# A change to a kernel

A Trainium2 kernel in raw Bass. Each change is traced through the code before it is run; then its result is given, and at the end why.

## The inputs

From the reference program:

~~~python
kernel_name = 'mk_perceiver_d2_seqx_r4_09e98b'
~~~

The reference program's inputs, by name, type and shape:

~~~text
x: float32 [8, 64, 256]
ctx_1024: float32 [8, 1024, 256]
fside_Bx16xSxS2_0: float32 [8, 16, 64, 1024]
L0_xattn_Wq: float32 [256, 256]
L0_xattn_Wk: float32 [256, 256]
L0_xattn_Wv: float32 [256, 256]
L0_xattn_Wo: float32 [256, 256]
L0_xattn_W1: float32 [1024, 256]
L0_xattn_b1: float32 [1024]
L0_xattn_W2: float32 [256, 1024]
L0_xattn_b2: float32 [256]
L0_xattn_g1: float32 [256]
L0_xattn_be1: float32 [256]
L0_xattn_g2: float32 [256]
L0_xattn_be2: float32 [256]
L0_attn_Ww: float32 [256, 256]
L0_attn_Wr: float32 [256, 256]
L0_attn_decay: float32 [4]
L0_attn_log_alpha: float32 [4]
L0_ffn_Wg: float32 [8, 256, 1024]
L0_ffn_Wu: float32 [8, 256, 1024]
L0_ffn_Wd: float32 [8, 1024, 256]
L1_xattn_Wq: float32 [256, 1024]
L1_xattn_Wkv: float32 [256, 2048]
L1_xattn_Wout: float32 [1024, 256]
L1_xattn_bout: float32 [256]
L1_attn_W_qkv: float32 [768, 256]
L1_attn_W_proj: float32 [256, 256]
L1_attn_b_proj: float32 [256]
L1_attn_ln_gamma: float32 [256]
L1_attn_ln_beta: float32 [256]
L1_attn_spatial_centers: float32 [256, 2]
L1_ffn_Wr: float32 [8, 256]
L1_ffn_br: float32 [8]
L1_ffn_W1: float32 [8, 1024, 256]
L1_ffn_b1: float32 [8, 1024]
L1_ffn_W2: float32 [8, 256, 1024]
L1_ffn_b2: float32 [8, 256]
~~~

## The kernel

This version passes the check below. Parts that the changes do not touch are left out, as marked.

~~~python
import numpy as np
import concourse.bass as bass
from concourse import mybir
from concourse.alu_op_type import AluOpType as ALU
F32 = mybir.dt.float32
F32R = mybir.dt.float32r
ACT = mybir.ActivationFunctionType
AX = mybir.AxisListType
P = 128
B, S, D = 8, 64, 256
TOK = B * S
NT = TOK // P
KC = D // P
KEYS = 1024
KT = KEYS // P
H, DK = 16, 16
FF, FC = 1024, 8
NEXP = 8
BLK = 64
OVER = TOK // BLK - 1
PAIRS = NEXP // 2 + (OVER + 1) // 2
ROW1 = KC * FF + FC * D + FC
# ... lines 23 to 30 stand in the diff
    p = np.arange(P)[:, None]
    c = np.arange(P)[None, :]
    c8 = np.arange(8)[None, :]
    i, j = np.arange(S)[None, :], p % S
    parts = {
        "ident": (p == c),
        "head8": (p // DK == c8),
# ... lines 38 to 44 stand in the diff
        "first": np.broadcast_to(8.0 - c8, (P, 8)),
        "ones": np.ones((P, P)),
        "earlier": (p < c),
        "column": np.broadcast_to(np.arange(2 * P), (P, 2 * P)),
        "row": p,
        "base": np.broadcast_to(BLK * c8, (P, NEXP)),
        "full": np.broadcast_to(BLK * np.arange(1, OVER + 1), (P, OVER)),
        "before": np.broadcast_to((BLK * (c8.T > c8)).reshape(1, -1), (P, NEXP * NEXP)),
        "upto": np.broadcast_to((BLK * (c8.T >= c8)).reshape(1, -1), (P, NEXP * NEXP)),
        "block": np.broadcast_to(BLK * np.arange(OVER), (P, OVER)),
# ... lines 55 to 59 left out
    at, where, cols = 0, {}, []
    for name, a in parts.items():
        a = np.asarray(a, np.float32)
        where[name] = (at, at + a.shape[1])
# ... lines 64 to 80 left out
class Chain:
    def __init__(self, eng, sem):
        self.eng, self.sem, self.base, self.n = eng, sem, 0, 0
    def add(self, ins):
        self.n += 1
        return ins.then_inc(self.sem, 1)
    def sync(self):
        self.eng.wait_ge(self.sem, self.base + self.n)
    def step(self, ins):
        self.add(ins)
        self.sync()
    def enter(self, i, per):
        self.before, self.per = self.base + self.n, per
        self.base, self.n = i * per + self.before, 0
    def leave(self, times):
        assert self.n == self.per, self.n
        self.base, self.n = self.before + times * self.per, 0
def perceiver(nc, A, out):
    sems = {}
    def sem(name):
        if name not in sems:
            sems[name] = nc.alloc_semaphore(name)
        return sems[name]
# ... lines 104 to 106 left out
    x_tok = sb("x_tok", NT, D)
# ... lines 108 to 111 left out
    tmp_tok = sb("tmp_tok", NT, D)
    xnT = sb("xnT", KC, TOK)
    aT_at = nc.sbuf_base
    aT = sb("aT", KC, TOK)
# ... lines 116 to 125 left out
    PS = nc.alloc_psum_tensor("PS", [P, 8, 512], F32)
    def C(name):
        a, b = CONST_AT[name]
        return consts[:, a:b]
    class Carve:
        def __init__(self, at=0):
# ... lines 132 to 150 left out
    def bank(n, k=1):
        return PS[:, n:n + k, :].rearrange("p a b -> p (a b)")
    def bcast(ap, axis, shape):
        return ap.unsqueeze(axis).to_broadcast([ap.shape[0], *shape])
    def settle(eng):
        eng.sem_inc(sem("waited"), 1)
# ... lines 157 to 167 left out
    ca.at = after_w
# ... lines 169 to 187 left out
    MT, IT, T, TT, X = (cb(MH, NT, S) for _ in range(5))
    CT = [None] + [cb(MH, NT, S) for _ in range(1, LEVELS)]
    vb, vnew = cb(NT, D), cb(NT, D)
    rkT, wkT = cb(KC, TOK), cb(KC, B, S)
    ssq, rinvB = cb(NT * MH), cb(NT * MH)
    cc = Carve(cb.at)
    CW = 6 * P
    stage = [cc(FC, CW) for _ in range(2)]
    cc = Carve(0)
    w_h, w_l = carve_r(cc, "w_h", 4, CW), carve_r(cc, "w_l", 4, CW)
    h_h, h_l = carve_r(cc, "h_h", 4, TOK), carve_r(cc, "h_l", 4, TOK)
# ... lines 199 to 217 stand in the diff
    PT = ce(NT, H // 2, P)
    mxe = ce(NT, H)
    Ze = hT_flat.rearrange("p (t h k) -> p t h k", t=NT, h=H)
    rie = tmp_tok[:].rearrange("p a b -> p (a b)").rearrange("p (k n) -> p k n", k=KC)
# ... lines 222 to 235 left out
    wrt, b2f = cf(KC, NEXP), cf(D)
# ... lines 237 to 258 left out
    def ln_stats(dve, ch, src, tiles):
        for t in tiles:
            ch.add(dve.bn_stats(stats[:, t, :], src[:, t, :]))
    def ln_dve(dve, ch, k, src, dst, signal=None):
# ... lines 263 to 275 left out
    def ln_act(act, k):
        act.wait_ge(sem("ln_var"), NT * k + 1)
        act.activation(std, mv[:, :, 1], ACT.Sqrt, bias=eps).then_inc(sem("ln_std"), 1)
# ... lines 279 to 286 left out
    def warm(pe, b, n):
        for _ in range(n):
            pe.matmul(PS[:, b, 0:D], C("ident"), consts[:, 0:D], start=True, stop=True)
    def tr_dve(dve, k, dst, b0=0, affine=None):
        dve.wait_ge(sem("tr_ps"), 2 * k - 1)
        if affine:
            dve.tensor_scalar(dst[:, 0], bank(b0), cols[:, 0:1], cols[:, 2:3], ALU.mult,
                              ALU.add).then_inc(sem("tr_sb"), 1)
        else:
            dve.tensor_copy(dst[:, 0], bank(b0)).then_inc(sem("tr_sb"), 1)
    def tr_act(act, k, dst, b0=0, affine=None):
        act.wait_ge(sem("tr_ps"), 2 * k)
        if affine:
            act.activation(dst[:, 1], bank(b0 + 1), ACT.Identity, scale=cols[:, 1:2],
                           bias=cols[:, 3:4]).then_inc(sem("tr_sb"), 1)
        else:
            act.copy(dst[:, 1], bank(b0 + 1)).then_inc(sem("tr_sb"), 1)
    def split_act(act, k, b0=0):
        act.wait_ge(sem("tr_ps"), 2 * k)
        for kc in range(KC):
            act.copy(xnT_h[:, kc], bank(b0 + kc)).then_inc(sem("tr_h"), 1)
    def split_dve(dve, n, b0=0):
        for kc in range(KC):
            dve.wait_ge(sem("tr_h"), 2 * n + kc - 1)
            dve.tensor_tensor(xnT_l[:, kc], bank(b0 + kc), wide(xnT_h[:, kc]), ALU.subtract)\
               .then_inc(sem("tr_l"), 1)
    def mm3(pe, out, a, b, start=True, stop=True):
        pe.matmul(out, a[0], b[0], start=start, stop=False)
        pe.matmul(out, a[0], b[1], start=False, stop=False)
        return pe.matmul(out, a[1], b[0], start=False, stop=stop)
# ... lines 317 to 325 left out
    def two(ap, i):
        return ap[:, 2 * i:2 * i + 2, :].rearrange("p a b -> p (a b)")
    def vec(i):
        return bcast(vecs[:, i, :], 1, (2, D))
    def pair(ap, i):
# ... lines 331 to 333 left out
    with nc.Block() as block:
        @block.sync
        def _(sp):
            sp.dma_start(x_tok[:], A["x"].rearrange("(t p) d -> p t d", p=P)).then_inc(sem("in_x"), 16)
            sp.dma_start(consts[:], A["consts"]).then_inc(sem("in_const"), 16)
            def w_in(dst, src, s):
                sp.dma_start(dst, src.rearrange("(k p) n -> p k n", p=P)).then_inc(sem(s), 16)
# ... lines 341 to 343 left out
            def context_in(b, first=False):
                if not first:
                    sp.wait_ge(sem("a_cl"), b * 2)
# ... lines 347 to 349 left out
            def bias_in(b, u, first=False):
                if not first:
                    for g in range(2):
                        sp.wait_ge(sem(f"a_tps{g}"), b * 8 + u - 7)
# ... lines 354 to 369 left out
            sp.wait_ge(sem("a_wkv"), 1)
            w_in(wo0, A["wo0"], "in_wo0")
            sp.wait_ge(sem("a_ot"), 2 * B + 1)
            w_in(w1_0, A["w1_0"], "in_w12")
            w_in(w2_0, A["w2_0"], "in_w12")
# ... lines 375 to 422 stand in the diff
        @block.gpsimd
        def _(pool):
            def context(b, i, first=False):
                pool.wait_ge(sem("a_ctx_in"), b * 16 + 16)
                if not first:
                    pool.wait_ge(sem("a_vps"), b * 4 - 4)
                    settle(pool)
                for ki in range(KC):
                    pool.tensor_copy(ctx_h[i][:, ki], ctxT0[:, ki]).then_inc(sem("a_ch"), 1)
                context_low(b, i)
            def context_low(b, i):
                for ki in range(KC):
                    pool.wait_ge(sem("a_ch"), b * 2 + ki + 1)
# ... lines 436 to 454 left out
            pool.dma_start(cols[:], A["cols"]).then_inc(sem("in_vecs"), 16)
            pool.dma_start(vecs[:], A["vecs"].partition_broadcast(P)).then_inc(sem("in_vecs"), 16)
            def masked(name):
                return bcast(C(name), 1, (NT, S))
            for h in range(MH):
                pool.wait_ge(sem("b_t"), h + 1)
                pool.tensor_tensor(TT[:, h], MT[:, h], masked("up0"), ALU.mult).then_inc(sem("b_pool"), 1)
                pool.wait_ge(sem("b_pool"), 2 * h + 1)
                pool.tensor_tensor(TT[:, h], masked("pick64"), TT[:, h], ALU.subtract).then_inc(sem("b_pool"), 1)
            for k in range(2, LEVELS):
                for h in range(MH):
                    pool.tensor_tensor(CT[k][:, h], MT[:, h], masked(f"up{k}"), ALU.mult)\
                        .then_inc(sem("b_pool"), 1)
            for h in range(MH):
# ... lines 469 to 488 stand in the diff
                for n, v in enumerate((V_LNG, V_LNB, V_BPROJ)):
                    if n == 0:
                        pool.wait_ge(sem("e_y"), 1)
                    else:
                        pool.wait_ge(sem("e_yown"), 4 * i + n)
                    pool.tensor_tensor(pair(y_tok, i), pair(y_tok, i), vec(v), ALU.mult if n == 0 else ALU.add)\
                        .then_inc(sem("e_yown"), 1)
                pool.wait_ge(sem("e_yown"), 4 * i + 3)
                pool.tensor_tensor(pair(x_tok, i), pair(x_tok, i), pair(y_tok, i), ALU.add)\
                    .then_inc(sem("e_yown"), 1)
            pool.wait_ge(sem("f_routed"), 4)
            for o in range(OVER):
                pool.wait_ge(sem("f_dn"), o // 2 + 1)
                pool.indirect_dma_start(wblk[o], None, A["wf"],
                                        bass.IndirectOffsetOnAxis(ap=rows[:, o:o + 1], axis=0))\
# ... lines 504 to 512 stand in the diff
            pe.wait_ge(sem("in_wq0"), 16)
            pe.wait_ge(sem("tr_sb"), 2)
            for mo in range(KC):
                for ki in range(KC):
                    last = pe.matmul(bank(2 + mo), wq0[:, ki, mo * P:(mo + 1) * P], xnT[:, ki],
                                     start=ki == 0, stop=ki == KC - 1)
# ... lines 519 to 558 left out
            def scores(b, i, q, half, first=False):
                pe.wait_ge(sem("a_kl"), b * 4 + 2 * q + half + 1)
                if q == 0 and half == 0:
                    pe.wait_ge(sem("a_qz"), b * 2 + 2)
                if not first:
                    pe.wait_ge(sem("a_z"), b * 16 + q * 8 + half * 4)
                c = slice(half * 512, (half + 1) * 512)
                for n, (part, k) in enumerate(((qz_h, kT_h), (qz_h, kT_l), (qz_l, kT_h))):
                    for j in range(4):
                        r = slice(32 * j, 32 * j + 32)
                        last = pe.matmul(bank(j), part[i][r, q].rearrange("p a b -> p (a b)"), k[r, q, c],
                                         start=n == 0, stop=n == 2)
                        if n == 2:
                            last.then_inc(sem("a_s"), 1)
# ... lines 573 to 580 left out
            def weighted(b, kc):
                if kc == 0:
                    pe.wait_ge(sem("a_vev"), b * 4 + 4)
                for g in range(2):
                    pe.wait_ge(sem(f"a_tev{g}"), b * 8 + 4 * kc + 4)
                pe.wait_ge(sem("a_ot"), b * 2 + kc + 1)
# ... lines 587 to 591 left out
                pe.wait_ge(sem("a_rl"), b * 2 + kc + 1)
# ... lines 593 to 651 left out
            tok_mm(pe, aT, wo0, 0, sem("a2_o"))
# ... lines 653 to 729 left out
            tr_pe(pe, 5, tmp_tok, 0)
            pe.wait_ge(sem("tr_sb"), 10)
            tok_mm(pe, aT, wr, 2, sem("b_out"))
            warm(pe, 7, 6)
            tr_pe(pe, 6, xn_tok)
            warm(pe, 7, 4)
# ... lines 736 to 745 stand in the diff
                    pe.wait_ge(sem("c_wl"), i * 16 + s + 17)
                    pe.wait_ge(sem("c_hd"), i * 16 + s + 1)
                    for at, b0, name in ((0, 0, "c_g"), (2, 2, "c_u")):
                        for ki in range(KC):
                            w = slice((at + ki) * P, (at + ki + 1) * P)
                            last = mm3(pe, bank(b0 + s % 2), (w_h[:, s % 4, w], w_l[:, s % 4, w]),
                                       (xnT_h[:, ki], xnT_l[:, ki]), ki == 0, ki == KC - 1)
# ... lines 753 to 756 left out
                        down(i - 1, s + 14)
            experts(0, first=True)
            with pe.Fori(1, NEXP // 2) as i:
# ... lines 760 to 765 stand in the diff
            pe.wait_ge(sem("tr_sb"), 12)
            pe.wait_ge(sem("in_wq1"), 16)
            def q_mm(c):
                if c >= 2:
                    pe.wait_ge(sem("d_qs"), c - 1)
                for ki in range(KC):
                    last = pe.matmul(bank(c % 2), wq1[:, ki, c * P:(c + 1) * P], xnT[:, ki],
                                     start=ki == 0, stop=ki == KC - 1)
# ... lines 774 to 776 left out
            for c in range(FC):
                if c + 1 < FC:
                    q_mm(c + 1)
                pe.wait_ge(sem("d_qs"), c + 1)
                for dc in range(KC):
                    for h2 in range(2):
                        if c:
                            pe.wait_ge(sem(f"d_ue{dc}"), 2 * (c - 1) + h2 + 1)
# ... lines 785 to 833 stand in the diff
                for ki in range(KC):
# ... lines 835 to 841 stand in the diff
            warm(pe, 7, 6)
            tr_pe(pe, 8, xn_tok)
            warm(pe, 2, 2)
            pe.wait_ge(sem("tr_sb"), 14)
            pe.wait_ge(sem("in_wqkv"), 32)
            for kc in range(KC):
                for qk in range(2):
                    for ki in range(KC):
                        w = slice(qk * D + kc * P, qk * D + (kc + 1) * P)
# ... lines 851 to 862 left out
            def scores(t):
                for kc in range(KC):
                    for b2 in range(2):
                        tk = slice((2 * t + b2) * S, (2 * t + b2 + 1) * S)
                        for j in range(4):
                            r, c = slice(32 * j, 32 * j + 32), (t % 2) * D + kc * P
                            last = pe.matmul(PS[64 * b2:64 * b2 + 64, 4 * (1 - t // 2) + j, c:c + P],
                                             qTe[r, kc, tk], kz[r, kc, :, tk], start=True, stop=True)
                last.then_inc(sem("e_s"), 1)
# ... lines 872 to 929 left out
            pe.wait_ge(sem("in_wrt"), 32)
# ... lines 931 to 1000 left out
            for p in range(PAIRS):
                blocks = [e for e in (p % 4 * 2, p % 4 * 2 + 1) if p < 4 or e < OVER]
                up(p, blocks)
                if p == 0:
                    pe.wait_ge(sem("f_routed"), 3)
                    pe.matmul(bank(4), C("ones"), placed.rearrange("p a b -> p (a b)"), start=True, stop=True)\
# ... lines 1007 to 1009 left out
                if p % 2 and p < PAIRS - 1:
                    gather(p // 2 + 1)
                down(p, blocks)
# ... lines 1013 to 1019 stand in the diff
                act.copy(ctx_h[0][:, ki], ctxT0[:, ki]).then_inc(sem("a_ch"), 1)
            tr_act(act, 1, xnT)
            act.wait_ge(sem("in_wkv0"), 32)
            act.copy(wk_h[:], wk0).then_inc(sem("a_wkvh"), 1)
            act.copy(wv_h[:], wv0).then_inc(sem("a_wkvh"), 1)
            context(0)
            context(1)
            for mo in range(KC):
                act.wait_ge(sem("a_qps"), mo + 1)
                act.mul(qT0[:, mo], bank(2 + mo), DK ** -0.5).then_inc(sem("a_qsb"), 1)
            for mo in range(KC):
                act.wait_ge(sem("a_qsb"), mo + 1)
                act.copy(q_h[:, mo], qT0[:, mo]).then_inc(sem("a_qh"), 1)
# ... lines 1033 to 1042 left out
            def exps(b, u):
                act.wait_ge(sem("a_z"), b * 16 + u // 4 * 8 + u % 4 + 5)
                act.activation(ring[:, u, :], ring[:, u, :], ACT.Exp, bias=nmax0[:, 1, u:u + 1], scale=-1.0,
                               accum_out=rsum0[:, u:u + 1]).then_inc(sem("a_exp"), 1)
# ... lines 1047 to 1092 left out
            act.activation(ed, dec, ACT.Exp, scale=-1.0).then_inc(sem("b_functions"), 1)
            act.wait_ge(sem("b_arguments"), 1)
            act.activation(lg, small[:, 56:60], ACT.Ln).then_inc(sem("b_functions"), 1)
            act.activation(alpha, lal, ACT.Exp).then_inc(sem("b_functions"), 1)
# ... lines 1097 to 1111 left out
            for i in range(2):
                act.wait_ge(sem("b_v"), i + 1)
                act.copy(two(vb, i), bank(2 + i)).then_inc(sem("b_copied"), 1)
# ... lines 1115 to 1122 left out
            for k in range(1, LEVELS):
                for h in range(MH):
                    act.wait_ge(sem("b_x"), 4 * (k - 1) + h + 1)
                    act.copy(X[:, h].rearrange("p a b -> p (a b)"), PS[:, h, 0:NT * S]).then_inc(sem("b_xsb"), 1)
            for i in range(2):
                act.wait_ge(sem("b_vn"), i + 1)
                act.copy(two(vnew, i), bank(4 + i)).then_inc(sem("b_vnsb"), 1)
            tr_act(act, 5, aT)
            ln_act(act, 5)
            def weights(i, s):
                if s % 8 == 0:
                    act.wait_ge(sem(f"c_w{s // 8 % 2}"), (i + s // 16) * 16 + 16)
                act.wait_ge(sem("c_dn"), i * 16 + s + 1)
                act.copy(w_h[:, s % 4, :], stage[s // 8 % 2][:, s % 8, :]).then_inc(sem("c_wh"), 1)
            def experts(i, last_two=False):
                for s in range(16):
# ... lines 1139 to 1143 left out
                    act.wait_ge(sem("c_dn"), i * 16 + s + 1)
                    act.copy(h_h[:, s % 4, :], hm[:, s % 2, :]).then_inc(sem("c_hh"), 1)
            weights(0, 0)
            weights(0, 1)
            split_act(act, 6)
# ... lines 1149 to 1154 stand in the diff
                act.wait_ge(sem("d_q"), c + 1)
                if c >= 2:
                    act.wait_ge(sem("d_u0"), 2 * (c - 1))
                    act.wait_ge(sem("d_u1"), 2 * (c - 1))
                act.mul(qs1[:, c % 2, :], bank(c % 2), XD ** -0.5).then_inc(sem("d_qs"), 1)
            queries(0)
            for c in range(FC):
                if c + 1 < FC:
# ... lines 1163 to 1196 stand in the diff
            ln_act(act, 7)
            tr_act(act, 8, xnT)
            ln_act(act, 8)
            half2 = C("half2")
# ... lines 1201 to 1213 left out
            def exps(t):
                act.wait_ge(sem("e_z"), t + 1)
                z = Ze[:, t].rearrange("p a b -> p (a b)")
                act.activation(z, z, ACT.Exp).then_inc(sem("e_e"), 1)
# ... lines 1218 to 1230 left out
            act.copy(PT[:, 3, 0:4, :].rearrange("p a b -> p (a b)"), bank(6)).then_inc(sem("e_te3"), 1)
            ln_act(act, 9)
            tr_act(act, 9, xnT)
            act.copy(xn_h, xn_tok[:]).then_inc(sem("f_xnh"), 1)
            act.wait_ge(sem("f_count"), 2)
            act.copy(ohT8[0:NEXP], PS[0:NEXP, 3, :]).then_inc(sem("f_turned"), 1)
            def tokens(g):
                act.wait_ge(sem("f_x"), g + 1)
                act.copy(xg.rearrange("p a b -> p (a b)"), bank(0)).then_inc(sem("f_xg"), 1)
            tokens(0)
            for p in range(PAIRS):
# ... lines 1242 to 1244 left out
                for c in range(4):
                    for n, e in enumerate(blocks):
                        at = n * 4 * BLK + c * BLK
                        act.activation(hb[:, c, n * BLK:(n + 1) * BLK], PS[:, 1, at:at + BLK], ACT.Relu,
                                       bias=bf1[e][:, c:c + 1]).then_inc(sem("f_ha"), 1)
                if p == 0:
                    act.wait_ge(sem("f_place"), 1)
                    act.copy(placeT, bank(4)).then_inc(sem("f_turned"), 1)
                if p % 2 and p < PAIRS - 1:
                    tokens(p // 2 + 1)
                act.wait_ge(sem("f_dn"), p + 1)
                act.copy(yb_h[:], PS[:, 5, 0:D]).then_inc(sem("f_yh"), 1)
        @block.vector
# ... lines 1258 to 1265 stand in the diff
            dve.memset(eps, EPS).then_inc(sem("ln_var"), 1)
            dve.wait_ge(sem("in_x"), 16)
            ln_stats(dve, ch, x_tok, range(NT))
            ln_dve(dve, ch, 1, x_tok, xn_tok, sem("tr_src"))
            tr_dve(dve, 1, xnT)
            def key(b, n):
                c = slice((n % 2) * 512, (n % 2 + 1) * 512)
                dve.wait_ge(sem("a_kh"), b * 4 + n + 1)
                dve.tensor_tensor(kT_l[:, n // 2, c], bank(tile_bank("K", n)), wide(kT_h[:, n // 2, c]),
                                  ALU.subtract).then_inc(sem("a_kl"), 1)
# ... lines 1276 to 1280 left out
            def inverse(b, kc):
                dve.wait_ge(sem("a_exp"), b * 8 + 4 * kc + 4)
                ch.step(dve.reciprocal(rinv0, rsum0[:, 4 * kc:4 * kc + 4]))
                dve.tensor_tensor(rdiag, bcast(rinv0, 2, (4, 32)), bcast(C("pair32"), 1, (4, 32)),
                                  ALU.mult).then_inc(sem("a_rl"), 1)
            def outputs(b, kc):
                dve.wait_ge(sem("a_pv"), b * 2 + kc + 1)
# ... lines 1288 to 1292 left out
            def scores(b, q, half, js, settled):
                for j in js:
                    u, c = 4 * q + j, slice(half * 512, (half + 1) * 512)
                    dve.wait_ge(sem("a_s"), b * 16 + q * 8 + half * 4 + j + 1)
                    if half == 0:
                        dve.wait_ge(sem(f"a_bias_in{u}"), b * 16 + 16)
                    else:
                        dve.wait_ge(sem("a_z"), b * 16 + q * 8 + j + 1)
                    if not settled:
                        settle(dve)
                    dve.tensor_tensor_reduce(out=ring[:, u, c], in0=bank(j), in1=ring[:, u, c], scale=-1.0,
                                             scalar=nmax0[:, 0, u:u + 1] if half else 3e38, op0=ALU.add,
                                             op1=ALU.min, accum_out=nmax0[:, half, u:u + 1])\
                        .then_inc(sem("a_z"), 1)
# ... lines 1307 to 1343 left out
            dve.tensor_tensor(wk_l[:], wk0, wide(wk_h[:]), ALU.subtract).then_inc(sem("a_wkv"), 1)
            dve.tensor_tensor(wv_l[:], wv0, wide(wv_h[:]), ALU.subtract).then_inc(sem("a_wkv"), 1)
            for mo in range(KC):
                dve.wait_ge(sem("a_qh"), mo + 1)
# ... lines 1348 to 1372 left out
            ln_dve(dve, ch, 2, y_tok, tmp_tok, sem("tr_src"))
# ... lines 1374 to 1401 left out
            dve.sem_inc(sem("x_tok"), 1)
            ln_stats(dve, ch, x_tok, range(NT))
            ln_dve(dve, ch, 4, x_tok, xn_tok, sem("tr_src"))
# ... lines 1405 to 1408 left out
            dve.reduce_sum(ssq, heads(tmp_tok), axis=AX.X).then_inc(sem("b_arguments"), 1)
# ... lines 1410 to 1420 left out
            for h in range(MH):
# ... lines 1422 to 1424 left out
                dve.tensor_tensor(T[:, h], tiles(C("pick64")), T[:, h], ALU.subtract).then_inc(sem("b_t"), 1)
                dve.tensor_tensor(CT[1][:, h], MT[:, h], tiles(C("up1")), ALU.mult).then_inc(sem("b_ct"), 1)
            for k in range(1, LEVELS):
                for h in range(MH):
# ... lines 1429 to 1434 left out
                    dve.tensor_tensor(T[:, h], T[:, h], blocks(4 + h), ALU.subtract).then_inc(sem("b_t"), 1)
# ... lines 1436 to 1449 left out
            dve.sem_inc(sem("x_tok"), 1)
            ln_dve(dve, ch, 5, x_tok, xn_tok, sem("tr_src"))
            def weights(i, s):
                dve.wait_ge(sem("c_wh"), i * 16 + s + 1)
                dve.tensor_tensor(w_l[:, s % 4, :], stage[s // 8 % 2][:, s % 8, :], wide(w_h[:, s % 4, :]),
                                  ALU.subtract).then_inc(sem("c_wl"), 1)
            def experts(i, last_two=False):
                for s in range(16):
# ... lines 1458 to 1464 left out
                    dve.tensor_tensor(h_l[:, s % 4, :], hm[:, s % 2, :], wide(h_h[:, s % 4, :]), ALU.subtract)\
                       .then_inc(sem("c_hl"), 1)
            weights(0, 0)
            weights(0, 1)
            split_dve(dve, 1)
            with dve.Fori(0, NEXP // 2 - 1) as i:
# ... lines 1471 to 1531 stand in the diff
                dve.wait_ge(sem("d_out"), i + 1)
                ch.step(dve.tensor_tensor(two(x_tok, i), bank(2 + i), two(x_tok, i), ALU.add))
                ln_stats(dve, ch, x_tok, (2 * i, 2 * i + 1))
            ch.sync()
            dve.sem_inc(sem("x_tok"), 1)
            ln_dve(dve, ch, 7, x_tok, xn_tok, sem("tr_src"))
            tr_dve(dve, 8, xnT)
            ln_stats(dve, ch, xn_tok, range(NT))
            ln_dve(dve, ch, 8, xn_tok, y_tok).then_inc(sem("e_y"), 1)
            dve.wait_ge(sem("e_qk"), 2)
            dve.tensor_tensor(kz[:, 0], bcast(bank(5), 1, (2, TOK)), bcast(C("half2"), 2, (2, TOK)),
                              ALU.mult).then_inc(sem("e_ksb"), 1)
# ... lines 1544 to 1548 left out
            def scores(t):
                s4 = PS[:, 4 * (1 - t // 2):4 * (1 - t // 2) + 4, (t % 2) * D:(t % 2 + 1) * D]\
                    .rearrange("p j (c k) -> p j c k", k=S)
                m4 = mxe[:, t].rearrange("p (j c) -> p j c", j=4)
                dve.wait_ge(sem("e_s"), 2 * (t // 2) + 2)
                ch.step(dve.reduce_max(m4, s4, axis=AX.X))
                dve.tensor_tensor(Ze[:, t].rearrange("p (j c) k -> p j c k", j=4), s4, bcast(m4, 3, (4, 4, S)),
                                  ALU.subtract).then_inc(sem("e_z"), 1)
            def output(n):
                tk = slice(n * D, (n + 1) * D)
                dve.wait_ge(sem("e_o"), 2 * n + 2)
                num, total = (PS[:, 2 * n + i, :].rearrange("p (k c) -> p k c", k=KC) for i in range(2))
                ch.step(dve.reciprocal(rie[:, :, tk], total))
                dve.tensor_tensor(aT[:, :, tk], num, rie[:, :, tk], ALU.mult).then_inc(sem("e_a"), 1)
# ... lines 1563 to 1574 left out
            dve.sem_inc(sem("x_tok"), 1)
            ln_dve(dve, ch, 9, x_tok, xn_tok, sem("tr_src"))
# ... lines 1577 to 1585 left out
            dve.tensor_tensor(oh8, eq8, bcast(top, 2, (NT, NEXP)), ALU.is_equal).then_inc(sem("f_routed"), 1)
# ... lines 1587 to 1590 left out
            dve.tensor_tensor(xn_l, xn_tok[:], wide(xn_h), ALU.subtract).then_inc(sem("f_routed"), 1)
# ... lines 1592 to 1608 left out
            ch.step(dve.tensor_tensor(starts3, bcast(blocks8, 1, (NEXP, NEXP)), square(C("before")), ALU.mult))
# ... lines 1610 to 1616 left out
            dve.tensor_tensor(placed, bcast(C("ident"), 1, (NT, P)), bcast(place, 2, (NT, P)), ALU.mult)\
# ... lines 1618 to 1626 left out
            for p in range(PAIRS):
# ... lines 1628 to 1630 left out
                for c in range(4, FC):
                    for n, e in enumerate(blocks):
                        at = n * 4 * BLK + (c - 4) * BLK
                        dve.tensor_scalar(hb[:, c, n * BLK:(n + 1) * BLK], PS[:, 2, at:at + BLK],
                                          bf1[e][:, c:c + 1], 0.0, ALU.add, ALU.max).then_inc(sem("f_hd"), 1)
# ... lines 1636 to 1643 left out
                dve.tensor_tensor(yb_l[:], PS[:, 5, 0:D], wide(yb_h[:]), ALU.subtract).then_inc(sem("f_yl"), 1)
# ... lines 1645 to 1648 left out
            dve.sem_inc(sem("x_tok"), 1)
def kernel(**inputs):
# ... lines 1651 to 1654 left out
    ctx = a["ctx_1024"]
    cols = np.concatenate([
        a["L0_xattn_g1"].reshape(KC, P).T, a["L0_xattn_be1"].reshape(KC, P).T,
        a["L0_xattn_b1"].reshape(FC, P).T,
        np.broadcast_to(a["L0_attn_decay"], (P, MH)), np.broadcast_to(a["L0_attn_log_alpha"], (P, MH))], 1)
    vecs = np.zeros((NVEC, D), np.float32)
    for i, k in enumerate(["L0_xattn_b2", "L0_xattn_g2", "L0_xattn_be2", "L1_xattn_bout", "L1_attn_b_proj",
                           "L1_attn_ln_gamma", "L1_attn_ln_beta"]):
        vecs[i] = a[k]
    vecs[V_RBR, :NEXP] = a["L1_ffn_br"]
# ... lines 1665 to 1671 stand in the diff
            [a[k].reshape(NEXP, KC, P, FC, P).transpose(0, 2, 3, 1, 4).reshape(NEXP, P, FC, KC * P)
             for k in ("L0_ffn_Wg", "L0_ffn_Wu")]
            + [a["L0_ffn_Wd"].reshape(NEXP, FC, P, D).transpose(0, 2, 1, 3)], 3),
        "wq1": a["L1_xattn_Wq"], "wkT1": a["L1_xattn_Wkv"][:, :XH * XD].T, "wv1": a["L1_xattn_Wkv"][:, XH * XD:],
        "wo1": a["L1_xattn_Wout"], "wqkv": t("L1_attn_W_qkv"), "wproj": t("L1_attn_W_proj"),
        "wrt": t("L1_ffn_Wr"), "b2f": a["L1_ffn_b2"],
        "wf": np.concatenate(
            [a["L1_ffn_W1"].reshape(NEXP, FF, KC, P).transpose(0, 3, 2, 1).reshape(NEXP * P, KC * FF),
             a["L1_ffn_W2"].reshape(NEXP, D, FC, P).transpose(0, 3, 2, 1).reshape(NEXP * P, FC * D),
# ... lines 1681 to 1684 left out
    A, sent = {}, {}
    for k, v in arrays.items():
        v = np.ascontiguousarray(v)
        sent[f"in_{k}"] = v
        A[k] = nc.dram_tensor(f"in_{k}", v.shape, mybir.dt.from_np(v.dtype), kind="ExternalInput").ap()
# ... lines 1690 to 1693 left out
~~~

## The check

Each version is built for the chip and then run in the instruction-level simulator with its race detector on. The run must end, and the outputs must be finite and agree with the reference within bounds. A version can fail by a data race, a semaphore race, a deadlock, NaN or inf, wrong values, a read of memory that it has not written, or a refusal by the build. The simulator fills memory that was never written with NaN and refuses most reads of bytes that still belong to an earlier tile. The race detector takes semaphore waits and drains, with what follows from them, as order. Queue order serves between TensorE's matmuls and transposes, except in the row-tile case below; on another engine it does not order a compute instruction's write after an earlier compute instruction's read, whatever the distance. It also counts as data races, when nothing orders them, two engines on one PSUM bank and 32-partition quadrant, reads included; two matmuls from different row tiles of one tiling mode into one bank and quadrant; and two Pool instructions in which different Q7 cores both read or both write the same 16 partitions, the cores being counted from each operand's start partition. A wait on an engine's compute instruction covers its earlier compute instructions. Most reads of SBUF or PSUM bytes last written under another tensor's name are refused, padding included.

## Change 1, to the kernel above

~~~diff
--- before.py
+++ after.py
@@ -23,8 +23,8 @@
 MH, MD = 4, 64
 LEVELS = 6
 XH, XD = 16, 64
-GRP, GI = 8, 8
 GM = KEYS // S
+PP = S // 2
 EPS = 1e-5
 BIG = 1e30
 def const_layout():
@@ -38,7 +38,7 @@
         "pair32": (p // 64 == np.arange(32)[None, :] // DK),
         "pick64": (p % 64 == np.arange(64)[None, :]),
         "half2": ((p % 32) // DK == np.arange(2)[None, :]),
-        "group": np.where(p % GI == c % GI, 0.0, -BIG),
+        "pair": np.where(p % 2 == np.arange(32)[None, :] % 2, 0.0, -BIG),
         "upper": i > j,
         "dist": np.where(i > j, i - j, 0),
         "low0": (j % 2 == 1) & (i == j - 1),
@@ -199,19 +199,18 @@
     sg, hm = cc(2, TOK), cc(2, TOK)
     assert cc.at <= cb.at
     cd = Carve()
-    U = cd(KC, XH, TOK)
+    U = [cd(B * PP, 2 * XH), None]
+    cd.at = 12288
+    wq1, wkT1 = cd(KC, FF), cd(FC, D)
     wv1, wo1 = cd(KC, FF), cd(FC, D)
     after_wo1 = cd.at
-    wq1, wkT1 = cd(KC, FF), cd(FC, D)
+    U[1] = cd(B * PP, 2 * XH)
     hT_flat = hT[:].rearrange("p a b -> p (a b)")
     ctxT1 = [cd(KC, KEYS), hT_flat[:, 0:KC * KEYS].rearrange("p (k n) -> p k n", k=KC)]
-    ctxG = [cd(GRP, D), hT_flat[:, KC * KEYS:].rearrange("p (g n) -> p g n", g=GRP)]
-    Ub = cd(KC, GRP, P)
-    after_ub = cd.at
-    Ub0 = [Ub[:, 0], tmp_tok[:].rearrange("p a b -> p (a b)").rearrange("p (g n) -> p g n", g=GRP)]
-    Z, PTx = cd(2, 4, P), cd(2, 4, P)
+    ctxG = [cd(8, D), hT_flat[:, KC * KEYS:].rearrange("p (g n) -> p g n", g=8)]
+    Z, PTx = cd(2, 8, 32), cd(2, 2, P)
     qs1 = cd(2, TOK)
-    mx1, rs1, ri1 = cd(2, 4), cd(2, 4), cd(2, 4)
+    mx1, rs1, ri1 = cd(2, 8), cd(2, 8), cd(2, 8)
     ce = Carve()
     qTe = ce(KC, TOK)
     kz = ce(KC, 2, TOK)
@@ -375,48 +374,42 @@
             w_in(ww, A["ww"], "in_wwr")
             w_in(wr, A["wr"], "in_wwr")
             sp.wait_ge(sem("a2_o"), 2)
-            with sp.Fori(0, NEXP // 2) as i:
+            for e2 in range(2):
+                sp.dma_start(stage[e2], A["wall"][e2:e2 + 1].rearrange("a p c n -> p (a c) n"))\
+                  .then_inc(sem(f"c_w{e2}"), 16)
+            with sp.Fori(1, NEXP // 2) as i:
                 for e2 in range(2):
                     sp.wait_ge(sem("c_wl"), i * 16 + 8 * e2 + 8)
                     settle(sp)
                     sp.dma_start(stage[e2], A["wall"][bass.ds(i * 2 + e2, 1)].rearrange("a p c n -> p (a c) n"))\
                       .then_inc(sem(f"c_w{e2}"), 16)
-            sp.wait_ge(sem("c_dn"), 4 + 8 * NEXP)
             w_in(wq1, A["wq1"], "in_wq1")
             w_in(wkT1, A["wkT1"], "in_wk1")
             w_in(wv1, A["wv1"], "in_wvo1")
+            sp.wait_ge(sem("c_dn"), 4 + 8 * NEXP)
             w_in(wo1, A["wo1"], "in_wvo1")
-            with sp.Fori(0, B // 2) as i:
-                for j in range(2):
-                    b = i * 2 + j
-                    sp.wait_ge(sem("d_sim"), b * 2 + 1)
-                    settle(sp)
-                    sp.dma_start(ctxT1[j], A["ctxT"][bass.ds(b, 1)].rearrange("a (k p) n -> p (a k) n", p=P))\
-                      .then_inc(sem(f"d_ctxT{j}"), 16)
-                    sp.wait_ge(sem("d_w"), b * 4 + 1)
-                    settle(sp)
-                    sp.dma_start(ctxG[j], A["ctxG"][bass.ds(b, 1)].rearrange("a p g n -> p (a g) n"))\
-                      .then_inc(sem(f"d_ctxG{j}"), 16)
-            for dc in range(KC):
-                sp.wait_ge(sem(f"d_u{dc}"), 2 * FC)
+            for b in range(B):
+                if b >= 2:
+                    sp.wait_ge(sem("d_sim"), b - 1)
+                sp.dma_start(ctxT1[b % 2], A["ctxD"][b].rearrange("(k p) n -> p k n", p=P))\
+                  .then_inc(sem(f"d_ctxT{b % 2}"), 16)
+                if b >= 2:
+                    sp.wait_ge(sem("d_w"), b - 1)
+                sp.dma_start(ctxG[b % 2], A["ctxG"][b]).then_inc(sem(f"d_ctxG{b % 2}"), 16)
+            sp.wait_ge(sem("d_o"), FC)
             w_in(wqkv, A["wqkv"], "in_wqkv")
             w_in(wproj, A["wproj"], "in_wqkv")
             def expert_in(e):
                 sp.dma_start(wblk[e], A["wf"][e * P:(e + 1) * P]).then_inc(sem(f"f_w{e // 2}"), 16)
-            sp.wait_ge(sem("d_w"), 4 * B + 5)
-            for e in (0, 1, 2):
-                expert_in(e)
-            sp.wait_ge(sem("d_o"), FC)
-            for e in (3, 4):
+            for e in range(5):
                 expert_in(e)
             sp.wait_ge(sem("d_out"), 2)
             expert_in(5)
             sp.wait_ge(sem("e_out"), 2)
+            w_in(wrt, A["wrt"], "in_wrt")
+            sp.dma_start(b2f[0:NEXP], A["b2f"]).then_inc(sem("in_wrt"), 16)
             for e in (6, 7):
                 expert_in(e)
-            sp.wait_ge(sem("x_tok"), 5)
-            w_in(wrt, A["wrt"], "in_wrt")
-            sp.dma_start(b2f[0:NEXP], A["b2f"]).then_inc(sem("in_wrt"), 16)
             sp.wait_ge(sem("x_tok"), 6)
             sp.dma_start(out.rearrange("(t p) d -> p t d", p=P), x_tok[:]).then_inc(sem("stored"), 16)
             sp.wait_ge(sem("stored"), 16)
@@ -469,20 +462,7 @@
                 pool.wait_ge(sem("b_copied"), 3 + h)
                 pool.tensor_tensor(IT[:, h], IT[:, h], bcast(decayed[:, h, :], 1, (NT, S)), ALU.mult)\
                     .then_inc(sem("b_pool"), 1)
-            pool.wait_ge(sem("d_ue0"), 2 * FC)
-            def grouped(i, j):
-                b = i * 2 + j
-                pool.wait_ge(sem("d_sim"), b * 2 + 1)
-                settle(pool)
-                pool.tensor_copy(Ub0[j].rearrange("p g (h i) -> p g h i", i=GI),
-                                 U[:, 0, :, bass.ds(b * S, S)].rearrange("p h (g i) -> p g h i", i=GI))\
-                    .then_inc(sem("d_ub0"), 1)
-            pool.wait_ge(sem("d_ub0"), 1)
-            grouped(0, 1)
-            with pool.Fori(1, B // 2) as i:
-                grouped(i, 0)
-                grouped(i, 1)
-            pool.wait_ge(sem("d_w"), 4 * B + 5)
+            pool.wait_ge(sem("d_w"), B)
             for n in range(2):
                 pool.memset(vpair[n][:], 0.0).then_inc(sem("e_set"), 1)
             for i in range(2):
@@ -504,9 +484,6 @@
                     .then_inc(sem(f"f_o{o // 2}"), 16)
         @block.tensor
         def _(pe):
-            pe.sem_inc(sem("d_sim"), 3)
-            pe.sem_inc(sem("d_w"), 5)
-            pe.sem_inc(sem("d_t"), 2)
             pe.sem_inc(sem("c_dn"), 4)
             pe.wait_ge(sem("in_const"), 16)
             tr_pe(pe, 1, xn_tok)
@@ -736,10 +713,10 @@
             pe.wait_ge(sem("tr_l"), 2)
             def down(i, s, start=False, stop=False):
                 pe.wait_ge(sem("c_hl"), i * 16 + s + 1)
-                for t in range(NT):
-                    tk = slice(t * P, (t + 1) * P)
-                    last = mm3(pe, PS[:, 4 + t, 0:D], (h_h[:, s % 4, tk], h_l[:, s % 4, tk]),
-                               (w_h[:, s % 4, 4 * P:], w_l[:, s % 4, 4 * P:]), start, stop)
+                for mo in range(KC):
+                    w = slice((4 + mo) * P, (5 + mo) * P)
+                    last = mm3(pe, bank(4 + mo), (w_h[:, s % 4, w], w_l[:, s % 4, w]),
+                               (h_h[:, s % 4, :], h_l[:, s % 4, :]), start, stop)
                 last.then_inc(sem("c_dn"), 1)
             def experts(i, first=False):
                 for s in range(16):
@@ -760,6 +737,14 @@
                 experts(i)
             down(NEXP // 2 - 1, 14)
             down(NEXP // 2 - 1, 15, stop=True)
+            warm(pe, 3, 1)
+            for kc in range(KC):
+                pe.wait_ge(sem("c_turn"), kc + 1)
+                for t in range(NT):
+                    last = pe.transpose(PS[:, 6 + t // 2, (t % 2) * D + kc * P:(t % 2) * D + (kc + 1) * P],
+                                        aT[:, kc, t * P:(t + 1) * P], C("ident"))
+                    if kc == 1 and t % 2:
+                        last.then_inc(sem("c_y"), 1)
             warm(pe, 3, 9)
             tr_pe(pe, 7, xn_tok)
             warm(pe, 3, 2)
@@ -785,49 +770,50 @@
                         r = slice(64 * h2, 64 * h2 + 64)
                         pe.matmul(bank(2 + 2 * h2 + dc), wkT1[r, c, dc * P:(dc + 1) * P], qs1[r, c % 2, :],
                                   start=True, stop=True).then_inc(sem(f"d_u{dc}"), 1)
-            def sims(i, j):
-                b = i * 2 + j
-                pe.wait_ge(sem(f"d_ctxT{j}"), i * 16 + 16)
-                pe.wait_ge(sem("d_ub0"), b + 1)
-                pe.wait_ge(sem("d_ub1"), b + 1)
-                for hf in range(2):
-                    pe.wait_ge(sem("d_z"), b * 2 + hf + 1)
-                    for g in range(4 * hf, 4 * hf + 4):
-                        for dc in range(KC):
-                            last = pe.matmul(PS[:, hf, (g % 4) * P:(g % 4 + 1) * P],
-                                             (Ub0[j] if dc == 0 else Ub[:, 1])[:, g, :],
-                                             ctxT1[j][:, dc, :].rearrange("p (m i) -> p m i", i=S)[:, :, g * GI:(g + 1) * GI],
-                                             start=dc == 0, stop=dc == KC - 1)
-                    last.then_inc(sem("d_sim"), 1)
-            def sums(i, j):
-                b = i * 2 + j
-                for hf in range(2):
-                    pe.wait_ge(sem("d_p"), b * 2 + hf + 1)
-                    for g in range(4):
-                        last = pe.transpose(PS[:, 2 + hf, g * P:(g + 1) * P], Z[:, hf, g, :], C("ident"))
-                    last.then_inc(sem("d_t"), 1)
-                pe.wait_ge(sem(f"d_ctxG{j}"), i * 16 + 16)
-                for hf in range(2):
-                    pe.wait_ge(sem("d_te"), b * 2 + hf + 1)
+            def sims(b):
+                pe.wait_ge(sem(f"d_ctxT{b % 2}"), b // 2 * 16 + 16)
+                if b >= 2:
+                    pe.wait_ge(sem("d_z"), b - 1)
+                for t in range(8):
                     for dc in range(KC):
-                        pe.wait_ge(sem(f"d_we{dc}"), b * 2 + hf + 1)
-                        for g in range(4):
-                            last = pe.matmul(PS[:, 4 + 2 * hf + dc, g * P:(g + 1) * P],
-                                             ctxG[j][:, 4 * hf + g, dc * P:(dc + 1) * P], PTx[:, hf, g, :],
-                                             start=True, stop=True)
-                        last.then_inc(sem("d_w"), 1)
-            sims(0, 0)
-            with pe.Fori(0, B // 2 - 1) as i:
-                sims(i, 1)
-                sums(i, 0)
-                sims(i + 1, 0)
-                sums(i, 1)
-            sims(B // 2 - 1, 1)
-            sums(B // 2 - 1, 0)
-            sums(B // 2 - 1, 1)
+                        for j in range(4):
+                            pp = 8 * (t % 4) + 4 * (t // 4) + j
+                            last = pe.matmul(PS[32 * j:32 * j + 32, b % 2, 32 * t:32 * t + 32], U[dc][:, b * PP + pp, :],
+                                             ctxT1[b % 2][:, dc, 32 * pp:32 * pp + 32], start=dc == 0, stop=dc == KC - 1)
+                last.then_inc(sem("d_sim"), 1)
+            def sums(b):
+                pe.wait_ge(sem("d_p"), b + 1)
+                if b >= 2:
+                    pe.wait_ge(sem("d_te"), b - 1)
+                for t2 in range(2):
+                    last = pe.transpose(PS[:, 2 + b % 2, t2 * P:(t2 + 1) * P],
+                                        Z[:, b % 2, 4 * t2:4 * t2 + 4, :].rearrange("p a b -> p (a b)"), C("ident"))
+                last.then_inc(sem("d_t"), 1)
+                pe.wait_ge(sem(f"d_ctxG{b % 2}"), b // 2 * 16 + 16)
+                pe.wait_ge(sem("d_te"), b + 1)
+                if b:
+                    for dc in range(KC):
+                        pe.wait_ge(sem(f"d_we{dc}"), b)
+                for dc in range(KC):
+                    for t2 in range(2):
+                        for j in range(4):
+                            for r in range(4):
+                                k, at = slice(32 * r, 32 * r + 32), dc * D + (4 * t2 + j) * 32
+                                last = pe.matmul(PS[:, 4 + r, at:at + 32], ctxG[b % 2][k, 4 * t2 + j, dc * P:(dc + 1) * P],
+                                                 PTx[k, b % 2, t2, 32 * j:32 * j + 32], start=True, stop=True)
+                last.then_inc(sem("d_w"), 1)
+            for dc in range(KC):
+                pe.wait_ge(sem(f"d_ue{dc}"), 2 * FC)
+            sims(0)
+            for b in range(B):
+                if b + 1 < B:
+                    sims(b + 1)
+                if b == 0:
+                    warm(pe, 3, 4)
+                sums(b)
             pe.wait_ge(sem("in_wvo1"), 32)
-            pe.wait_ge(sem("d_we0"), 2 * B + 2)
-            pe.wait_ge(sem("d_we1"), 2 * B + 2)
+            pe.wait_ge(sem("d_we0"), B)
+            pe.wait_ge(sem("d_we1"), B)
             for c in range(FC):
                 if c >= 2:
                     pe.wait_ge(sem("d_oe"), c - 1)
@@ -835,7 +821,7 @@
                     for h2 in range(2):
                         last = pe.matmul(PS[64 * h2:64 * h2 + 64, c % 2, :],
                                          wv1[:, ki, (2 * c + h2) * XD:(2 * c + h2 + 1) * XD],
-                                         U[:, ki, 2 * c + h2, :], start=ki == 0, stop=ki == KC - 1)
+                                         U[ki][:, :, 4 * c + 2 * h2:4 * c + 2 * h2 + 2], start=ki == 0, stop=ki == KC - 1)
                 last.then_inc(sem("d_o"), 1)
             pe.wait_ge(sem("d_oe"), FC)
             tok_mm(pe, hT, wo1, 2, sem("d_out"))
@@ -1013,7 +999,6 @@
             scatter(PAIRS - 1, last_pair=True).then_inc(sem("f_done"), 1)
         @block.scalar
         def _(act):
-            act.sem_inc(sem("d_we1"), 2)
             ln_act(act, 1)
             def context(ki):
                 act.wait_ge(sem("a_ctx_in"), 16)
@@ -1149,6 +1134,9 @@
             with act.Fori(0, NEXP // 2 - 1) as i:
                 experts(i)
             experts(NEXP // 2 - 1, last_two=True)
+            act.wait_ge(sem("c_dn"), 4 + 8 * NEXP)
+            act.wait_ge(sem("c_turn"), 1)
+            act.copy(aT[:, 1], bank(5)).then_inc(sem("c_turn"), 1)
             ln_act(act, 6)
             tr_act(act, 7, xnT)
             def queries(c):
@@ -1163,34 +1151,26 @@
                     queries(c + 1)
                 for h2 in range(2):
                     act.wait_ge(sem("d_u1"), 2 * c + h2 + 1)
-                    act.copy(U[:, 1, 2 * c + h2, :], bank(3 + 2 * h2)).then_inc(sem("d_ue1"), 1)
-            act.wait_ge(sem("d_ue0"), 2 * FC)
-            act.copy(Ub0[0].rearrange("p g (h i) -> p g h i", i=GI),
-                     U[:, 0, :, 0:S].rearrange("p h (g i) -> p g h i", i=GI)).then_inc(sem("d_ub0"), 1)
+                    act.copy(U[1][:, :, 4 * c + 2 * h2:4 * c + 2 * h2 + 2],
+                             bank(3 + 2 * h2).rearrange("p (q i) -> p q i", i=2)).then_inc(sem("d_ue1"), 1)
             def exps(b):
-                for hf in range(2):
-                    act.wait_ge(sem("d_z"), b * 2 + hf + 3)
-                    for g in range(4):
-                        last = act.activation(Z[:, hf, g, :], Z[:, hf, g, :], ACT.Exp, bias=mx1[:, hf, g:g + 1],
-                                              scale=-1.0, accum_out=rs1[:, hf, g:g + 1])
-                    last.then_inc(sem("d_e"), 1)
+                act.wait_ge(sem("d_z"), b + 1)
+                z = Z[:, b % 2].rearrange("p a b -> p (a b)")
+                act.activation(z, z, ACT.Exp).then_inc(sem("d_e"), 1)
             def transposed(b):
-                for hf in range(2):
-                    act.wait_ge(sem("d_t"), b * 2 + hf + 3)
-                    act.copy(PTx[:, hf].rearrange("p a b -> p (a b)"), bank(2 + hf)).then_inc(sem("d_te"), 1)
+                act.wait_ge(sem("d_t"), b + 1)
+                act.copy(PTx[:, b % 2].rearrange("p a b -> p (a b)"), PS[:, 2 + b % 2, 0:2 * P])\
+                   .then_inc(sem("d_te"), 1)
             def summed(b):
-                for hf in range(2):
-                    act.wait_ge(sem("d_w"), b * 4 + hf * 2 + 7)
-                    act.copy(U[:, 1, :, bass.ds(b * S + hf * 32, 32)].rearrange("p h (g i) -> p g h i", g=4),
-                             PS[:, 5 + 2 * hf, :].rearrange("p (g h i) -> p g h i", g=4, h=XH))\
-                       .then_inc(sem("d_we1"), 1)
+                act.wait_ge(sem("d_w"), b + 1)
+                act.copy(U[1][:, b * PP:(b + 1) * PP, :].rearrange("p (r q) n -> p r (q n)", r=4),
+                         PS[:, 4:8, D:2 * D]).then_inc(sem("d_we1"), 1)
             exps(0)
-            with act.Fori(1, B) as b:
-                transposed(b - 1)
-                exps(b)
-                summed(b - 1)
-            transposed(B - 1)
-            summed(B - 1)
+            for b in range(B):
+                transposed(b)
+                if b + 1 < B:
+                    exps(b + 1)
+                summed(b)
             for c in range(FC):
                 act.wait_ge(sem("d_o"), c + 1)
                 act.copy(hT[:, c, :], bank(c % 2)).then_inc(sem("d_oe"), 1)
@@ -1258,8 +1238,6 @@
         def _(dve):
             ch = Chain(dve, sem("dve_own"))
             dve.sem_inc(sem("a_ot"), 1)
-            dve.sem_inc(sem("d_z"), 2)
-            dve.sem_inc(sem("d_we0"), 2)
             dve.sem_inc(sem("c_hd"), 2)
             dve.sem_inc(sem("c_wl"), 16)
             dve.memset(zero8, 0.0).then_inc(sem("c_zero"), 1)
@@ -1471,61 +1449,46 @@
                 experts(i)
             experts(NEXP // 2 - 1, last_two=True)
             dve.wait_ge(sem("c_dn"), 4 + 8 * NEXP)
-            for t in range(NT):
-                ch.add(dve.tensor_tensor(x_tok[:, t, :], PS[:, 4 + t, 0:D], x_tok[:, t, :], ALU.add))
+            dve.tensor_copy(aT[:, 0], bank(4)).then_inc(sem("c_turn"), 1)
+            for i in range(2):
+                dve.wait_ge(sem("c_y"), i + 1)
+                ch.step(dve.tensor_tensor(two(x_tok, i), bank(6 + i), two(x_tok, i), ALU.add))
+                ln_stats(dve, ch, x_tok, (2 * i, 2 * i + 1))
             ch.sync()
             dve.sem_inc(sem("x_tok"), 1)
-            ln_stats(dve, ch, x_tok, range(NT))
             ln_dve(dve, ch, 6, x_tok, xn_tok, sem("tr_src"))
             tr_dve(dve, 7, xnT)
             for c in range(FC):
                 for h2 in range(2):
                     dve.wait_ge(sem("d_u0"), 2 * c + h2 + 1)
-                    dve.tensor_copy(U[:, 0, 2 * c + h2, :], bank(2 + 2 * h2)).then_inc(sem("d_ue0"), 1)
-            def grouped(b):
-                settle(dve)
-                dve.tensor_copy(Ub[:, 1].rearrange("p g (h i) -> p g h i", i=GI),
-                                U[:, 1, :, bass.ds(b * S, S)].rearrange("p h (g i) -> p g h i", i=GI))\
-                   .then_inc(sem("d_ub1"), 1)
+                    dve.tensor_copy(U[0][:, :, 4 * c + 2 * h2:4 * c + 2 * h2 + 2],
+                                    bank(2 + 2 * h2).rearrange("p (q i) -> p q i", i=2)).then_inc(sem("d_ue0"), 1)
             def scores(b):
-                for hf in range(2):
-                    dve.wait_ge(sem("d_sim"), b * 2 + hf + 4)
-                    dve.wait_ge(sem("d_t"), b * 2 + hf + 1)
-                    settle(dve)
-                    for g in range(4):
-                        last = dve.tensor_tensor_reduce(out=Z[:, hf, g, :], in0=PS[:, hf, g * P:(g + 1) * P],
-                                                        in1=C("group"), scale=-1.0, scalar=3e38, op0=ALU.add,
-                                                        op1=ALU.min, accum_out=mx1[:, hf, g:g + 1])
-                    last.then_inc(sem("d_z"), 1)
+                z, m = Z[:, b % 2], mx1[:, b % 2, :]
+                dve.wait_ge(sem("d_sim"), b + 1)
+                if b >= 2:
+                    dve.wait_ge(sem("d_t"), b - 1)
+                ch.step(dve.tensor_tensor(z, PS[:, b % 2, 0:D].rearrange("p (t n) -> p t n", t=8),
+                                          bcast(C("pair"), 1, (8, 32)), ALU.add))
+                ch.step(dve.reduce_max(m, z, axis=AX.X))
+                dve.tensor_tensor(z, z, bcast(m, 2, (8, 32)), ALU.subtract).then_inc(sem("d_z"), 1)
             def probabilities(b):
-                for hf in range(2):
-                    dve.wait_ge(sem("d_e"), b * 2 + hf + 1)
-                    ch.step(dve.reciprocal(ri1[:, hf, :], rs1[:, hf, :]))
-                    dve.tensor_tensor(Z[:, hf], Z[:, hf], bcast(ri1[:, hf, :], 2, (4, P)), ALU.mult)\
-                       .then_inc(sem("d_p"), 1)
+                z, total, inv = Z[:, b % 2], rs1[:, b % 2, :], ri1[:, b % 2, :]
+                dve.wait_ge(sem("d_e"), b + 1)
+                ch.step(dve.reduce_sum(total, z, axis=AX.X))
+                ch.step(dve.reciprocal(inv, total))
+                dve.tensor_tensor(z, z, bcast(inv, 2, (8, 32)), ALU.mult).then_inc(sem("d_p"), 1)
             def summed(b):
-                for hf in range(2):
-                    dve.wait_ge(sem("d_w"), b * 4 + hf * 2 + 6)
-                    settle(dve)
-                    dve.tensor_copy(U[:, 0, :, bass.ds(b * S + hf * 32, 32)].rearrange("p h (g i) -> p g h i", g=4),
-                                    PS[:, 4 + 2 * hf, :].rearrange("p (g h i) -> p g h i", g=4, h=XH))\
-                       .then_inc(sem("d_we0"), 1)
-            dve.wait_ge(sem("d_ue1"), 2 * FC)
-            grouped(0)
+                dve.wait_ge(sem("d_w"), b + 1)
+                dve.tensor_copy(U[0][:, b * PP:(b + 1) * PP, :].rearrange("p (r q) n -> p r (q n)", r=4),
+                                PS[:, 4:8, 0:D]).then_inc(sem("d_we0"), 1)
             scores(0)
-            grouped(1)
             probabilities(0)
-            with dve.Fori(1, B - 1) as b:
-                ch.enter(b - 1, 2)
-                scores(b)
-                grouped(b + 1)
-                probabilities(b)
-                summed(b - 1)
-                ch.leave(B - 2)
-            scores(B - 1)
-            probabilities(B - 1)
-            summed(B - 2)
-            summed(B - 1)
+            for b in range(B):
+                if b + 1 < B:
+                    scores(b + 1)
+                    probabilities(b + 1)
+                summed(b)
             ch.step(dve.tensor_tensor(pair(x_tok, 0), pair(x_tok, 0), vec(V_BOUT), ALU.add))
             ch.step(dve.tensor_tensor(pair(x_tok, 1), pair(x_tok, 1), vec(V_BOUT), ALU.add))
             for i in range(2):
@@ -1665,7 +1628,8 @@
     arrays = {
         "x": a["x"].reshape(TOK, D), "bias": a["fside_Bx16xSxS2_0"], "consts": CONST,
         "ctxT": ctx.transpose(0, 2, 1),
-        "ctxG": ctx.reshape(B, GM, GRP, GI, D).transpose(0, 1, 3, 2, 4).reshape(B, P, GRP, D),
+        "ctxD": ctx.reshape(B, GM, PP, 2, D).transpose(0, 4, 2, 1, 3).reshape(B, D, KEYS),
+        "ctxG": ctx.reshape(B, GM, 4, 8, 2, D).transpose(0, 2, 1, 4, 3, 5).reshape(B, P, 8, D),
         "wq0": t("L0_xattn_Wq"), "wk0": t("L0_xattn_Wk"), "wv0": t("L0_xattn_Wv"), "wo0": t("L0_xattn_Wo"),
         "w1_0": t("L0_xattn_W1"), "w2_0": t("L0_xattn_W2"), "ww": t("L0_attn_Ww"), "wr": t("L0_attn_Wr"),
         "wall": np.concatenate(
~~~

### Trace

1. The diff, hunk by hunk.
- Constants: `PP = 32`; mask "pair" [128, 32] replaces "group".
- Carve `cd`: `U[0]` at 0, `cd.at = 12288`, `wq1, wkT1, wv1, wo1`, then `U[1]`; `Z` (2,8,32), `PTx` (2,2,128); `Ub` removed.
- SP: first `stage` loads peeled; `wq1, wkT1, wv1` issued above the `c_dn` wait; context loop unrolled; `wqkv` and experts 0-4 behind `d_o`; `wrt`, `b2f` behind `e_out`.
- Pool: `grouped` removed; `d_w` wait becomes 8.
- PE, ACT, DVE: presets of `d_sim, d_w, d_t, d_we1, d_z, d_we0` removed.
- PE: `down` writes banks 4, 5; transposes into banks 6, 7 (`c_turn`, `c_y`); new `sims`, `sums`; new `U` slices.
- ACT, DVE: copies into `aT`; new softmax; `summed` reads `PS[:, 4:8, ...]`.
- Host: `ctxD`, new `ctxG`.

2. `stage` loads. `c_wl` is preset to 16. The old trip 0 waited for 8 and 16, both met by the preset, so peeling drops no real wait. The last wait, i=3, e2=1, is `c_wl >= 64`: 48 of the 64 DVE splits are done.

3. Do the early loads of `wq1, wkT1, wv1` land on live bytes? Each is 2048 elements. In elements, which matches `KC * FF`-sized carves, they cover 12288 to 18432, and `wo1` covers 18432 to 20480.
The phase-c carve from 0 holds `w_h, w_l` (3072 each), `h_h, h_l` (2048 each), `sg, hm` (1024 each). The total is 12288, the new `cd.at`.
`stage` starts at `cb.at`. The printed `cb` carves give 10 × 1024 + 2 × 1024 + 2 × 1024 + 32 = 14368, plus earlier carves that are left out. If `stage` began below 18432 the loads would overwrite it while it is read; the start of `cb` is not printed, so this cannot be formed.
Against phase-b buffers, `c_wl >= 64` follows all of DVE's phase-b work by DVE's own later increment. `wo1` stays behind `c_dn >= 68`.

4. New `down`. `w = 4P:5P, 5P:6P` lies inside `CW = 6P`. K is 128, the moving operand has 512 columns, and each `mo` has its own bank, so `start` clears only its own group. `c_dn` goes 4 + 64 = 68, as waited for.

5. The turn. DVE waits `c_dn >= 68`, copies bank 4 to `aT[:, 0]`, `c_turn` = 1. ACT waits `c_turn >= 1`, copies bank 5, `c_turn` = 2, so the two increments are ordered. PE waits 1, then 2.
`c_y` is raised at kc=1, t=1 (bank 6 complete) and t=3 (bank 7). DVE reads bank 6 while PE writes bank 7. Each (t, kc) fills columns `(t%2)*256 + kc*128`, matching `two(x_tok, i)`. `warm(pe, 3, 1)` touches bank 3, last read before `c_hl`, which `down` waited for.

6. `U` fill. `bank(...)` viewed as (256, 2) goes to columns `4c+2h2 : +2`, that is head h at `2h + i`. The maximum is 28+2+2 = 32. PE waits `d_ue0, d_ue1 >= 16` before `sims(0)`, so every column is written first.

7. `sims(b)`. `pp = 8*(t%4) + 4*(t//4) + j` runs from 0 to 31. K = 128, M = 32, output partitions `32j`: column tiles, one row tile. The `dc=1` matmul accumulates straight after its `dc=0` in the same quadrant and columns. A later `start` clears bits, not data, per the Trainium skill's "PSUM — Partial Sum Buffer". Bank reuse: b=2 waits `d_z >= 1`, b=7 waits 6, each the end of `scores(b-2)`.
SP: b=2 waits `d_sim >= 1` and `d_w >= 1`; one DMA is in flight per semaphore. Both slots are free by then.

8. Softmax and cycles. DVE order: scores0, prob0, scores1, prob1, summed0, scores2. ACT order: exps0, transposed0, exps1, summed0. PE order: sims0, sims1, warm, sums0, sims2. `scores(2)` waits `d_t >= 1` before overwriting `Z[:, 0]`. `sums(1)` needs `d_p >= 2`, `d_we0, d_we1 >= 1`, all reachable. `ctxT` for b=2 needs only `d_w >= 1` ahead of it on SP. No cycle forms. The mask has 16 zero entries in each row, so the sum is at least 1. `warm(pe, 3, 4)` precedes `sums(1)` on PE, and bank 3's earlier reader is covered by `d_ue1`.

9. `sums(b)` matmuls. `k = 32r:32r+32` gives four row tiles, and row tile r writes only bank `4 + r`. Different row tiles never share a bank within the loop. The indices agree: row tile r, group g = `4*t2 + j` is pair `8r + g`; `sims` put `pp = 8r + 4*t2 + j` at t = `4*t2 + r`. Columns `dc*256 + g*32` reach 512 at most.

10. Who reads banks 4-7 after `sums(b)`? `d_w` is now raised once per b, by `last.then_inc(sem("d_w"), 1)` after both `dc`.
DVE: `dve.wait_ge(sem("d_w"), b + 1)`, then `tensor_copy(U[0]..., PS[:, 4:8, 0:D])`.
ACT: `act.wait_ge(sem("d_w"), b + 1)`, then `act.copy(U[1]..., PS[:, 4:8, D:2 * D])`.
Both read banks 4, 5, 6, 7 on all 128 partitions, in different columns. The old code kept them apart: banks 4, 6 for DVE, banks 5, 7 for ACT.

11. Does any wait order these two reads at b=0? Before `summed(0)` DVE waited `d_e >= 2`, which covers ACT up to `exps(1)`; ACT's `summed(0)` comes after that. Before `summed(0)` ACT waited `d_t >= 1`, `d_z >= 2` and `d_w >= 1`; `d_z >= 2` covers DVE up to `scores(1)`, and `d_w >= 1` follows `d_p >= 1` only. DVE's `summed(0)` comes later than both. Neither engine waits on `d_we0` or `d_we1` here; only PE does, in `sums(1)`. The two copies are unordered.
The Trainium skill's "PSUM — Partial Sum Buffer" states that a ScalarE read and a VectorE read of one bank and quadrant collide, also at disjoint columns. The check counts this pair as a data race. It recurs for b = 0 to 7.

12. Remaining places. `wv1` matmuls wait `d_we0, d_we1 >= 8` and `in_wvo1 >= 32`; the moving operand (256, 2) has 512 columns in token order. Pool's `d_w >= 8` is reached; the places of `vpair`, `wblk`, `wqkv`, `wrt` are left out, so their moved loads cannot be tested. `ctxD` and `ctxG` shapes match `ctxT1` and `ctxG[j]`.

13. Weighing. Each new operand traced has a legal start partition and size, so no refusal follows from the printed lines. The overlap in step 3 is only possible and rests on unprinted offsets. The bank conflict of steps 10 and 11 lacks an ordering wait on every schedule and is first met at `summed(0)`. The forecast is a data race on PSUM banks 4-7.

Verdict before the run: it fails with a data race (chance of passing: 4 in 100).

### Result

The version failed with a data race.

~~~text
PsumBankConflict: PSUM bank conflict (core 0): Activation READ(PS) and the earlier DVE READ(PS) both use PSUM bank 4, partitions 0-31, and nothing orders them: the earlier instruction is DVE instruction #831 and engine Activation is only synchronized with DVE instructions through #827.
Prior Instruction I-7891 : DVE TensorCopy wait:S[d_w]>=1 out=[dt.float32@arena_set:[[36000, 128], [1, 1024]]] in=[dt.float32@PS_set+2048:[[4096, 128], [512, 4], [1, 256]]]  update:S[d_we0]++1
Current Instruction I-6655 : ACT TensorCopy wait:S[d_w]>=1 out=[dt.float32@arena_set+20480:[[36000, 128], [1, 1024]]] in=[dt.float32@PS_set+2304:[[4096, 128], [512, 4], [1, 256]]]  update:S[d_we1]++1
~~~

## Trying a fix

Steps 10 and 11 found it: I-6655 is the scalar engine's `summed(0)` copy and I-7891 (#831) the vector engine's, both reading bank 4; synchronization through #827 stops short. ACT must wait for `d_we0` to reach `b + 1`, keeping the four row-tile banks.

~~~diff
--- before.py
+++ after.py
@@ -1164,4 +1164,5 @@
             def summed(b):
                 act.wait_ge(sem("d_w"), b + 1)
+                act.wait_ge(sem("d_we0"), b + 1)
                 act.copy(U[1][:, b * PP:(b + 1) * PP, :].rearrange("p (r q) n -> p r (q n)", r=4),
                          PS[:, 4:8, D:2 * D]).then_inc(sem("d_we1"), 1)
~~~

Each ACT read now follows the DVE read of the same `b`; the next DVE read needs `d_w` at `b + 2`, raised only after PE has waited for `d_we1` at `b + 1`. No cycle forms: `exps(b + 1)` and `transposed(b)` precede the new wait, so DVE can reach `summed(b)`. Counts and space stay unchanged. The remaining risk is a hidden overlap among the moved loads, whose offsets are partly left out. Chance of passing: 85 in 100.

The patched version passed the check.

The patched version passed, with the race detector reporting nothing between the two copies for any `b`; it was not run on a chip. The wait cures the fault by adding the missing order. It gives up the overlap of ACT's and DVE's `summed(b)` copies and leaves the rest of the change in place. The forecast named the moved loads as a risk resting on left-out offsets; the check found no fault there. No other printed place shows the same slip.

## Why change 1 failed

Two engines must not use one PSUM bank and quadrant unordered, reads at disjoint columns included. The rule comes from the check and from the Trainium skill's "PSUM — Partial Sum Buffer". The original kernel needed no wait between the copies, because DVE read banks 4, 6 and ACT banks 5, 7.

A run on a chip would probably go wrong: that page reports a collision error and mostly wrong read data when such reads overlap, which is likely here since one `d_w` increment releases both (not run).

The trace in hindsight. The forecast before the first run was right, and steps 10 and 11 decided it. Step 8 has one false claim: "`ctxT` for b=2 needs only `d_w >= 1` ahead of it on SP". That load waits for `d_sim >= 1`; `d_w >= 1` follows it and precedes `ctxG` for b=2 and `ctxT` for b=3. The message's offset 20480 for `U[1]` agrees with step 3's layout. Step 3's `stage` overlap, step 5's last reader of bank 3 and step 12's moved loads rested on left-out lines; the patched version keeps those lines and passes, so the check finds no fault there. Step 11's recurrence for b = 1 to 7 follows from the code, but the failing run reported only the first pair.

To carry over. When a change relocates matmul outputs that DVE and ACT evacuate together, list the banks and quadrants each engine reads. A split by columns inside one bank and quadrant needs waits that order the two engines' accesses; a split by bank or by quadrant does not.
